# A change to a kernel

A Trainium2 kernel in raw Bass. Each change is traced through the code before it is run; then its result is given, and at the end why.

## The kernel

This version passes the check below. Parts that the changes do not touch are left out, as marked.

~~~python
from contextlib import ExitStack
import concourse.bass as bass
from concourse import mybir
F32 = mybir.dt.float32
F32R = mybir.dt.float32r
BF16 = mybir.dt.bfloat16
I32 = mybir.dt.int32
ALU = mybir.AluOpType
ACT = mybir.ActivationFunctionType
AX = mybir.AxisListType
P = 128
BANK = 512
# ... lines 13 to 15 left out
        self.engine, self.passed = engine, {}
    def wait_ge(self, *events):
        for sem, value in zip(events[::2], events[1::2]):
            if value > self.passed.get(id(sem), 0):
                self.passed[id(sem)] = value
                self.engine.wait_ge(sem, value)
class Sems:
    def __init__(self, nc, ctx):
        self.nc, self.ctx, self.back, self.n = nc, ctx, [], 0
    def take(self):
        if self.back:
            return self.back.pop(0)
        self.n += 1
        return self.ctx.enter_context(self.nc.semaphore(f"s{self.n}")), 0
# ... lines 30 to 32 left out
class Signal:
    def __init__(self, phase, *shape):
        self.sem, self.first = phase.sems.take()
        self.shape, self.made = shape, 0
        phase.signals.append(self)
    def at(self, *index):
        n = 0
        assert len(index) == len(self.shape)
        for size, i in zip(self.shape, index):
            assert 0 <= i < size
            n = n * size + i
        return self.sem, self.first + n + 1
    def up(self, *index):
        assert self.at(*index)[1] == self.first + self.made + 1, (index, self.made)
        self.made += 1
        return self.sem, 1
    def ends(self):
        return [(self.sem, self.first + self.made)]
# ... lines 51 to 54 left out
    def at(self, name):
        return super().at(self.names.index(name))
    def up(self, name):
        assert self.names[self.made] == name, (name, self.made)
        self.made += 1
        return self.sem, 1
class Loads:
    def __init__(self, phase, slots, each=1):
# ... lines 63 to 65 left out
    def at(self, n):
        sem, first = self.slots[n % len(self.slots)]
        return sem, first + 16 * self.each * (n // len(self.slots) + 1)
    def up(self, n):
        k = n % len(self.slots)
        assert self.made[k] // self.each == n // len(self.slots)
        self.made[k] += 1
        return self.slots[k][0], 16
# ... lines 74 to 78 left out
class Banks:
    def __init__(self, psum, first, n):
        self.psum, self.first, self.n, self.next = psum, first, n, 0
        self.free, self.of = {}, {}
    def take(self, *key, width=1):
        self.next = -(-self.next // width) * width
        k = self.first + self.next % self.n
        self.next += width
        self.of[key] = k
        return k
    def freed(self, k):
        return self.free.get(k, (None, 0))
    def view(self, *key):
        return self.psum[:, self.of[key], :]
def f32(ap):
    return ap.bitcast(F32)
def products(pairs):
    out = []
    for (ah, al), (bh, bl) in pairs:
        out += [(al, bh), (ah, bl), (ah, bh)]
    return out
def xattn_block(nc, dims, ins, const, out):
    B, T, D, E, M, NH, I = (dims[k] for k in ("B", "T", "D", "E", "M", "NH", "I"))
    HD, CC = D // NH, E
    CHD = CC // NH
    DT, TT, ET, MT = D // P, T // P, E // P, M // P
    assert T == BANK and D == BANK and M == 2 * BANK and HD == 32 and CHD == 16
    GH = P // HD
# ... lines 107 to 110 left out
    pe, act, dve, pool, sp = queues = [Queue(e) for e in every_engine]
    def alloc(ctx, name, shape, dt=F32):
        return ctx.enter_context(nc.sbuf_tensor(name, shape, dt))
    def allocs(ctx, name, n, shape, dt=F32):
# ... lines 115 to 123 left out
    psum = top.enter_context(nc.psum_tensor("psum", [P, 8, BANK], F32))
    def gemm(o, passes):
        for i, (lhsT, rhs) in enumerate(passes):
            last = nc.tensor.matmul(o, lhsT, rhs, start=(i == 0), stop=(i == len(passes) - 1))
        return last
    def T_(ap_pair, *idx):
        return ap_pair[0][idx], ap_pair[1][idx]
    every = slice(None)
    def tile(i, n=P):
        return slice(i * n, (i + 1) * n)
    def subtract(o, a, b):
        return nc.vector.tensor_tensor(o, a, b, ALU.subtract)
    def scaled(o, src, norm, t, r):
        return nc.vector.scalar_tensor_tensor(out=o, in0=src, scalar=norm_ws[:, norm, t:t + 1], in1=r, op0=ALU.mult,
                                              op1=ALU.mult)
    hT = alloc(top, "hT", [P, B, DT, T])
# ... lines 140 to 144 left out
    norm_ws = alloc(top, "norm_ws", [P, 4, DT])
# ... lines 146 to 165 left out
    with ExitStack() as ph:
# ... lines 167 to 171 left out
        with ExitStack() as setup:
            phase = Phase(sems)
            staging = allocs(setup, "wstage", 4, [P, D])
# ... lines 175 to 203 left out
            def setup_sp():
# ... lines 205 to 221 left out
                cols = ins["mask_cols"].rearrange("p (b t) -> p b t", b=B)
# ... lines 223 to 294 left out
                v.tensor_copy(turn_r[:, :], turn_raw[:, :]).then_inc(*prep.up("turn"))
# ... lines 296 to 307 left out
        phase = Phase(sems)
# ... lines 309 to 320 left out
        rstd = alloc(ph, "n0_rstd", [P, T])
# ... lines 322 to 328 left out
        for n, use in enumerate(turns):
            if use[0] != "S":
                load_of[use] = sum(u[0] != "S" for u in turns[n % 2:n:2]) * 2 + n % 2
        x_hi, x_lo = Signal(phase, B, DT), Signal(phase, B, DT)
# ... lines 333 to 347 left out
        mean_made, rooted, rstd_made = Signal(phase, B - 1), Signal(phase, B - 1), Signal(phase, B - 1)
# ... lines 349 to 352 left out
        def l0_sp():
            def load(kind, b, j, view, src):
                n = turn_of[kind, b, j]
                if n >= 2:
                    sp.wait_ge(*read_at(n - 2))
                nc.sync.dma_start(view(mem_in[n % 2]), src).then_inc(*mem_loaded.up(load_of[kind, b, j]))
# ... lines 359 to 361 left out
                    load("T", b, j, lambda s: s[:, :], ins["ctxT"][b, tile(f), tile(half, T)])
# ... lines 363 to 367 left out
                    src = ins["ctx"][b].rearrange("(t p) e -> p t e", p=P)[:, tile(j, MT // 4), :]
# ... lines 369 to 472 left out
                    a.activation(memT[0][:, f, tile(half, T)], mem_in[turn_of["T", b, j] % 2][:, :], ACT.Copy).then_inc(
                        *memT_hi.up(b, j))
# ... lines 475 to 554 left out
                    subtract(memT[1][:, f, tile(half, T)], mem_in[turn_of["T", b, j] % 2][:, :],
                             f32(memT[0][:, f, tile(half, T)])).then_inc(*memT_lo.up(b, j))
# ... lines 557 to 595 left out
                            v.tensor_tensor(rstd[:, :], rstd[:, :], mem_in[turn_of["S", b - 1, t] % 2][:, :],
                                            ALU.add).then_inc(*square_added.up(b - 1, t - 1))
# ... lines 598 to 641 left out
    with ExitStack() as ph:
        phase = Phase(sems)
# ... lines 644 to 646 left out
        staging = allocs(ph, "qkv_stage", 2, [P, D])
        xs = [pair(ph, f"xn{i}", [P, DT, T]) for i in range(2)]
        tmp = allocs(ph, "xn_tmp", 2, [P, T])
        square = alloc(ph, "n1_sq", [P, T])
        rstd = alloc(ph, "n1_rstd", [P, T])
# ... lines 652 to 661 left out
        steps = {b: ([("sums", ("h", B - 1)), ("finish", ("h", B - 1))] if b == 0 else [])
# ... lines 663 to 674 left out
        mean_made, rooted, rstd_made = (Signal(phase, len(norms)) for _ in range(3))
        normed0_last = Signal(phase, DT)
        scaled_x, x_hi, x_lo = (Signal(phase, B, DT) for _ in range(3))
# ... lines 678 to 730 left out
        def qkv_act():
            a = nc.scalar
            def sums(norm):
# ... lines 734 to 753 left out
            def weight(n):
                w, _, t, part = weights[n]
# ... lines 756 to 801 left out
        def qkv_dve():
            v = nc.vector
            def sums(norm):
# ... lines 805 to 824 left out
            def weight(n):
                w, _, t, part = weights[n]
# ... lines 827 to 836 left out
                v.tensor_tensor(prod[:, :], banks.view("turn", b, i), sin[:, :], ALU.mult).then_inc(*by_sin.up(b, i))
# ... lines 838 to 898 left out
        def qkv_sp():
            def load(n):
                _, name, t, part = weights[n]
                if n >= 2:
                    sp.wait_ge(*w_lo.at(n - 2))
                nc.sync.dma_start(staging[n % 2][:, :], ins[name][tile(t), tile(part, D)]).then_inc(*stage_in.up(n))
# ... lines 905 to 933 left out
    with ExitStack() as ph:
        phase = Phase(sems)
        NEG = 3 * HD
        GROUPS, N = B * DT, B * DT * GH
        PAIRS = N // 2
# ... lines 939 to 946 left out
        sums = allocs(ph, "ssums", 2, [P, T])
        ctx = allocs(ph, "sctx", 2, [P, T])
        xs = pair(ph, "cx", [P, DT, T])
        xe = allocs(ph, "cxe", 2, [P, T])
        sets, accs, outs = Banks(psum, 0, 6), Banks(psum, 6, 1), Banks(psum, 7, 1)
# ... lines 952 to 962 left out
        dense_made, dense_l, dense_set, added = (Signal(phase, B, DT, 2), Signal(phase, B, DT), Signal(phase, B, DT),
# ... lines 964 to 967 left out
        def turned_groups(n):
            return [g for g in range(GROUPS) if n == max(0, 4 * g - 2)]
# ... lines 970 to 974 left out
        def closing(n, after):
            return [p // 2 for p in out_ended(n - after) if p % 2]
        def dense_piece(n):
            b, f = divmod(n - 24, GROUPS)
            return [(b, f)] if 0 <= b < B and f < DT else []
# ... lines 980 to 987 left out
        def self_pe():
# ... lines 989 to 1004 left out
            def values(p, part):
                (b, f), h = divmod(p // 2, DT), 2 * (p % 2)
                if part == 0:
                    k = accs.take("out", p)
                    pe.wait_ge(*accs.freed(k))
                    accs.free[k] = ctx_out.at(p) + sums_out.at(p)
                k = accs.of["out", p]
                pe.wait_ge(*exped.at(2 * p + 1))
                pe.wait_ge(*v_loaded.at(b))
                pe.wait_ge(*ones_set.at())
                for j in ((0, 3), (1, 2))[part]:
                    w = T - j * P
                    cols = slice(at_of[w], at_of[w] + w)
                    for i in range(4):
                        head = (f * GH + h + i % 2) * HD
                        o = nc.tensor.matmul(psum[tile(i, HD), k, j * P:T],
                                             v_in[b % 2][:, j, head:head + HD] if i < 2 else ones[:, :],
                                             probs[(2 * p + i % 2) % 5][:, cols], start=(j == 0), stop=(j == 2),
                                             skip_group_check=True)
                o.then_inc(*out_made.up(p, part))
            def dense(b, f):
# ... lines 1026 to 1104 left out
        def self_dve():
# ... lines 1106 to 1109 left out
            for n in range(STEPS):
# ... lines 1111 to 1150 left out
                for half in range(2):
                    for g in closing(n, half):
                        cols = tile(half, T // 2)
# ... lines 1154 to 1169 left out
        def self_sp():
            def load(g):
                b, f = divmod(g, DT)
                if g >= 3:
                    sp.wait_ge(*col_made.at(GH * (g - 3) + GH - 1))
                for tile_, part, order in ((q_in[g % 3], 0, (0, 1, 0)), (k_in[g % 3], 1, (0, 0, 1))):
                    for j, hl in enumerate(order):
                        nc.sync.dma_start(f32(tile_[j * HD:(j + 1) * HD, :, :]),
                                          self_qk[b, part, f, hl, :, :].rearrange("(h r) t -> r h t", h=GH)).then_inc(
                            *loaded.up(g))
# ... lines 1180 to 1211 left out
    with ExitStack() as ph:
        KR = 3 * CHD
        HP = P // 2
        PAIRS, PAR = 2, 2
        VW = 2 * CHD
        GROUPS = B * NH // 4
        U = PAIRS * MT
        N = GROUPS * U
        GPT = P // (4 * CHD)
        SLOTS = 3
# ... lines 1222 to 1224 left out
        v_rows = alloc(ph, "xv_rows", [P, MT, 4 * CHD])
# ... lines 1226 to 1239 left out
        with ExitStack() as mid:
            phase = Phase(sems)
            wcq = pair(mid, "wcq", [P, DT, CC])
            staging = allocs(mid, "cq_stage", 4, [P, CC])
            squares = allocs(mid, "n2_sq", 2, [P, T])
            rstd = allocs(mid, "n2_rstd", B, [P, T])
# ... lines 1246 to 1251 left out
            mean_made, rooted, rstd_made = Signal(phase, B), Signal(phase, B), Signal(phase, B)
            scaled_x, x_hi, x_lo = Signal(phase, B, DT), Signal(phase, B, DT), Signal(phase, B, DT)
# ... lines 1254 to 1309 left out
            def queries_dve():
# ... lines 1311 to 1314 left out
                def halves(b):
                    for t in range(DT):
# ... lines 1317 to 1319 left out
                        scaled(tmp[t][:, :], hT[:, b, t, :], 2, t, rstd[b][:, :]).then_inc(*scaled_x.up(b, t))
# ... lines 1321 to 1323 left out
                for b in range(B):
                    for t in range(1, DT):
# ... lines 1326 to 1328 left out
                        v.tensor_tensor(rstd[b][:, :], rstd[b][:, :], squares[(b * (DT - 1) + t - 1) % 2][:, :],
                                        ALU.add).then_inc(*square_added.up(b, t - 1))
                for t in range(DT):
                    dve.wait_ge(*w_hi.at(t))
                    subtract(wcq[1][:, t, :], staging[t][:, :], f32(wcq[0][:, t, :])).then_inc(*w_lo.up(t))
                for b in range(B):
                    dve.wait_ge(*rooted.at(b))
                    v.reciprocal(rstd[b][:, :], rstd[b][:, :]).then_inc(*rstd_made.up(b))
                halves(0)
                for b in range(B):
                    if b + 1 < B:
                        halves(b + 1)
                    for i in range(ET):
                        dve.wait_ge(*q_hi.at(b, i))
                        subtract(q_out[i % 2][1][:, :], banks.view("q", b, i), f32(q_out[i % 2][0][:, :])).then_inc(
# ... lines 1344 to 1349 left out
        phase = Phase(sems)
        phase.signals += phase0.signals
        wcd = pair(ph, "wcd", [P, ET, D])
        parts = allocs(ph, "xmax", 2, [P, PAR, U])
        peaks = allocs(ph, "xpeak", 2, [P, U])
        neg = [pair(ph, f"xneg{i}", [U, P]) for i in range(2)]
        raw = allocs(ph, "xraw", 2, [P, T])
        ctx = allocs(ph, "xctx", 2, [P, T])
        sums = allocs(ph, "xsums", 2, [P, T])
# ... lines 1359 to 1364 stand in the diff
        up_w = [tuple(k[:, :, :].rearrange("p a m -> p (a m)")[:, tile(half, UP)].rearrange("p (t i) -> p t i", i=P)
                      for half in range(2)) for k in k_in[1:] + k_in[:1]]
        down_w = [(q[:, 0, :], q[:, 1, :]) for q in q_in[1:] + q_in[:1]]
        values0 = v_in[0][:, :, :, :].rearrange("p a b c -> p (a b c)")
# ... lines 1369 to 1375 stand in the diff
        FULL = GROUPS // 2
        L_MLP, V_MLP = ("l_gate", "l_up", "l_down"), ("v_gate", "v_up", "v_down")
        wcd_in, wcd_hi, wcd_lo = Loads(phase, 2), Signal(phase, ET), Signal(phase, ET)
        loaded, v_loaded, neg_in = Loads(phase, SLOTS, each=12), Loads(phase, 1), Loads(phase, 2, each=4)
        row_made, maxed = Signal(phase, N), Signal(phase, N)
        topped, peaks_turned, neg_hi, neg_lo = (Signal(phase, GROUPS) for _ in range(4))
        col_made, exped, out_made = Signal(phase, N), Signal(phase, N), Signal(phase, N // PAIRS)
        spread = Signal(phase, GROUPS)
        raw_out, compacted = Signal(phase, GROUPS), Loads(phase, 2, each=8)
# ... lines 1385 to 1402 stand in the diff
                n, range(n + LEAD, min(n + LEAD + 1, N)))
# ... lines 1404 to 1410 stand in the diff
            return [m // U for m in value_unit(n) if m % U == U - 1]
# ... lines 1412 to 1424 stand in the diff
            return early_stage[i][j][:, :].rearrange("p (t i) -> p t i", i=P), [h[:, tile(j, DT), :] for h in up_w[i]]
        def rows_of(i):
            return min(P, I - i * P)
# ... lines 1428 to 1432 left out
        def load_part(names, i, j):
            n, cols = rows_of(i), slice(i * P, i * P + rows_of(i))
# ... lines 1435 to 1437 left out
        def cross_pe():
            def row(m):
# ... lines 1440 to 1442 left out
                k = sets.take("row", m, width=2)
                pe.wait_ge(*loaded.at(g))
                pe.wait_ge(*sets.freed(k))
                for par in range(PAR):
                    rows = slice(HP * par, HP * par + KR)
                    r = nc.tensor.matmul(psum[:, k + par, :], q_in[g % SLOTS][rows, pr, tile(i)],
                                         k_in[g % SLOTS][rows, pr, tile(half, BANK)], start=True, stop=True)
                r.then_inc(*row_made.up(m))
                sets.free[k] = maxed.at(m)
            def turn(g):
# ... lines 1453 to 1458 stand in the diff
                g, u = divmod(m, U)
                t = u // PAIRS
                pe.wait_ge(*spread.at(g))
                pe.wait_ge(*v_ones.at(g % 2))
                if t == 0:
                    k = accs.take("out", g)
                    pe.wait_ge(*accs.freed(k))
                    accs.free[k] = raw_out.at(g)
                k = accs.of["out", g]
                pe.wait_ge(*exped.at(m))
                for h in range(PAIRS * PAR):
                    pr, par = divmod(h, PAR)
                    o = nc.tensor.matmul(psum[tile(h, 32), k, :], v_in[g % 2][:, t, h, :],
# ... lines 1472 to 1494 stand in the diff
                        pe.wait_ge(*early_lo.at(0, 1))
                    k = sets.take("col", n, width=2)
                    pe.wait_ge(*neg_in.at(g))
                    pe.wait_ge(*sets.freed(k))
                    for par in range(PAR):
                        rows = slice(HP * par, HP * par + KR + 2)
                        c = nc.tensor.matmul(psum[:, k + par, :], k_in[g % SLOTS][rows, pr, tile(t)],
                                             q_in[g % SLOTS][rows, pr, :], start=True, stop=True)
# ... lines 1503 to 1538 stand in the diff
                act.wait_ge(*wcd_in.at(i))
                a.activation(wcd[0][:, i, :], staging[i][:, :], ACT.Copy).then_inc(*wcd_hi.up(i))
            for n in range(-2, STEPS):
                if 0 <= n < N:
                    k = sets.of["col", n]
# ... lines 1544 to 1548 left out
                for g in ending(n):
                    act.wait_ge(*out_made.at(MT * g + MT - 1))
                    if g >= 2:
# ... lines 1552 to 1564 stand in the diff
                    stage, halves = early_part(i, j)
                    act.wait_ge(*early_in.at(3 * i + j))
                    act.wait_ge(*col_made.at(U * (GROUPS - 2 + i) - 1))
                    a.activation(halves[0], stage, ACT.Copy).then_inc(*early_hi.up(i, j))
# ... lines 1569 to 1571 left out
        def cross_dve():
            v = nc.vector
            for i in range(ET):
                dve.wait_ge(*wcd_hi.at(i))
                subtract(wcd[1][:, i, :], staging[i][:, :], f32(wcd[0][:, i, :])).then_inc(*wcd_lo.up(i))
            for n in range(-2, STEPS):
                for m in row_units(n):
                    g, u = divmod(m, U)
                    k = sets.of["row", m]
# ... lines 1581 to 1584 left out
                for g in topped_groups(n):
                    dve.wait_ge(*maxed.at(U * g + U - 1))
                    if g >= 2:
                        dve.wait_ge(*peaks_turned.at(g - 2))
# ... lines 1589 to 1595 stand in the diff
                        dve.wait_ge(*neg_in.at(g - 2))
                    v.tensor_scalar(hi[:, :], psum[0:U, k, 0:P], -1.0, None, ALU.mult).then_inc(*neg_hi.up(g))
# ... lines 1598 to 1620 stand in the diff
                pool.wait_ge(*v_loaded.at(g))
                pool.wait_ge(*v_ones.at(g % 2))
                if g >= 2:
                    pool.wait_ge(*out_made.at(MT * (g - 1) - 1))
                p.tensor_copy(v_in[g % 2][:, :, :, 0:CHD],
                              v_rows[:, :, :].rearrange("p t (h r) -> p t h r", h=4)).then_inc(*spread.up(g))
            def divide(m):
                pool.wait_ge(*compacted.at(m))
                pool.wait_ge(*inverse_in.at(m))
                p.tensor_tensor(ctx[m % 2][:, :], ctx[m % 2][:, :], sums[m % 2][:, :], ALU.mult).then_inc(*divided.up(m))
            def low(m):
                f = m % ET
                pool.wait_ge(*cs_hi.at(m))
                p.tensor_tensor(cs[1][:, f, :], ctx[m % 2][:, :], f32(cs[0][:, f, :]), ALU.subtract).then_inc(
                    *cs_lo.up(m))
            p.memset(power[:, :], -0.5).then_inc(*power_set.up())
            values(0)
# ... lines 1638 to 1664 stand in the diff
                        pool.wait_ge(*rstd_diag.at(b - 1))
                    p.tensor_tensor(rstd_t[:, :], mean_t[:, :], power[:, :], ALU.pow).then_inc(*rstd_made.up(b))
                    pool.wait_ge(*rstd_made.at(b))
                    p.tensor_tensor(staging[0][:, :].rearrange("p (t n) -> p t n", n=P),
# ... lines 1669 to 1675 stand in the diff
                for i, j in EARLY_AT.get(n - 1, []):
                    stage, halves = early_part(i, j)
                    pool.wait_ge(*early_hi.at(i, j))
# ... lines 1679 to 1681 left out
        def cross_sp():
            def load(g):
                b, i = divmod(g, NH // 4)
                f, part0 = i // GPT, (i % GPT) * 4 * CHD
                slot = g % SLOTS
                sp.wait_ge(*pads.at(slot, PAR - 1))
                if g >= SLOTS:
                    sp.wait_ge(*col_made.at(U * (g - SLOTS + 1) - 1))
                for tile_, dram, order in ((q_in[slot], cross_q, (0, 1, 0)), (k_in[slot], cross_k, (0, 0, 1))):
                    for j, hl in enumerate(order):
                        heads = dram[b, f, hl, part0:part0 + 4 * CHD, :].rearrange("(h a r) t -> a r h t", h=PAIRS, a=PAR)
                        for par in range(PAR):
                            nc.sync.dma_start(f32(tile_[HP * par + CHD * j:HP * par + CHD * (j + 1), :, :]),
                                              heads[par]).then_inc(*loaded.up(g))
            def load_values(g):
                b, i = divmod(g, NH // 4)
                if g:
                    sp.wait_ge(*spread.at(g - 1))
# ... lines 1700 to 1702 left out
            def compact(g):
                m, rows = g // 2, HP * (g % 2)
                sp.wait_ge(*raw_out.at(g))
                if g >= 2:
                    sp.wait_ge(*inverse_out.at(g - 2))
                nc.sync.dma_start(sums_t[g % 2][:, :], raw[g % 2][CHD:P:2 * CHD, :]).then_inc(*sums_in.up(g))
                if m >= 2:
                    sp.wait_ge(*cs_lo.at(m - 2))
# ... lines 1711 to 1713 left out
            def store_inverse(g):
                sp.wait_ge(*inverted.at(g))
                nc.sync.dma_start(cross_sums[g].rearrange("h (p c) -> (h p) c", c=4 * T // P),
                                  sums_t[g % 2][:, :]).then_inc(*inverse_out.up(g))
            def load_inverse(g):
                m, rows = g // 2, HP * (g % 2)
                sp.wait_ge(*inverse_out.at(g))
                nc.sync.dma_start(sums[m % 2][rows:rows + HP, :],
                                  cross_sums[g].unsqueeze(1).to_broadcast([4, CHD, T])).then_inc(*inverse_in.up(m))
            for i in range(ET):
                nc.sync.dma_start(staging[i][:, :], ins["cdense_w"][tile(i), :]).then_inc(*wcd_in.up(i))
# ... lines 1725 to 1728 left out
            load(1)
            load(2)
            for n in range(-2, STEPS):
                for g in turned_groups(n):
                    sp.wait_ge(*neg_lo.at(g))
                    for par in range(PAR):
                        for part in range(2):
                            at = HP * par + KR + part
                            row = f32(q_in[g % SLOTS][at:at + 1, :, :]).rearrange("o h (t n) -> o (h t) n", n=P)
# ... lines 1738 to 1755 stand in the diff
                    sp.wait_ge(*out_made.at(MT * (GROUPS - 1) - 1))
                    load_early(0, 2)
                    sp.wait_ge(*cs_lo.at(FULL - 2))
                    for j in range(3):
                        load_early(1, j)
            store_inverse(GROUPS - 1)
            load_inverse(GROUPS - 1)
# ... lines 1763 to 1769 left out
        LAST = B - 1
# ... lines 1771 to 1773 left out
        def expert(phase, names, units, order, prepared, ready, free, early, tails):
            J, NU = len(units), len(order)
# ... lines 1776 to 1782 left out
            down_made, added = Signal(phase, NU, DT), Signal(phase, NU, DT)
# ... lines 1784 to 1792 left out
            def like(view, n, j):
                shape = units[j][2](n).shape
                return view.rearrange("p (b n) -> p b n", b=shape[1]) if len(shape) == 3 else view
            def mlp_sp():
                for i in range(n_early, IT):
# ... lines 1798 to 1803 stand in the diff
                            *(downs_in.up(i - n_early) if j == 2 else ups_in.up(2 * (i - n_early) + j)))
            def mlp_pe():
                def down_product(m):
# ... lines 1807 to 1809 left out
                    for f in range(DT):
                        k = o_banks.take("o", m, f)
                        pe.wait_ge(*hid_lo.at(m))
                        pe.wait_ge(*o_banks.freed(k))
# ... lines 1814 to 1816 left out
                for m, (i, j) in enumerate(order):
                    n, u = rows_of(i), up_w[i % 3]
                    for part in range(2):
                        k = gu_banks.take("gu", m, part)
                        if m >= there:
                            pe.wait_ge(*ready(j))
                            pe.wait_ge(*split(i, 1))
                            pe.wait_ge(*gu_banks.freed(k))
# ... lines 1825 to 1831 left out
            def mlp_act():
                a = nc.scalar
                def weights(i):
                    for j in range(3):
# ... lines 1836 to 1840 left out
                        a.activation(halves[0], stage, ACT.Copy).then_inc(*w_hi.up(i - n_early, j))
# ... lines 1842 to 1857 left out
            def mlp_dve():
# ... lines 1859 to 1875 left out
                for m, (i, j) in enumerate(order):
# ... lines 1877 to 1880 left out
                    v.tensor_tensor(s, psum[0:n, gu_banks.of["gu", m, 1], :], s, ALU.mult).then_inc(*gated.up(m))
                    dve.wait_ge(*gated.at(m))
                    v.tensor_tensor(like(s, n, j), like(s, n, j), units[j][2](n), ALU.mult).then_inc(*masked.up(m))
# ... lines 1884 to 1901 left out
        def tail_pe(m, banks):
            if m == 1:
                pe.wait_ge(*cs_lo.at(FULL - 1))
                for f in range(DT):
                    k = banks.take("dense", f)
                    pe.wait_ge(*banks.freed(k))
                    gemm(psum[:, k, :], products([(T_(wcd, every, t, tile(f)), T_(cs, every, t, every))
                                                  for t in range(ET)])).then_inc(*last_dense.up(f))
                    banks.free[k] = last_added.at(f)
            if m == 2:
                k = banks.take("mean", width=4)
                pe.wait_ge(*last_sum.at(DT - 2))
                pe.wait_ge(*banks.freed(k))
                gemm(psum[:, k, :], [(mean_w[:, :], rstd[:, :])]).then_inc(*last_mean.up())
                banks.free[k] = last_root.at()
        def tail_act(m, banks):
# ... lines 1918 to 1924 stand in the diff
                    act.wait_ge(*last_added.at(t))
                    if t == DT - 1:
                        act.wait_ge(*last_sum.at(0))
                    a.activation(last_tmp[(t - 1) % 2][:, :] if t else rstd[:, :], hT[:, LAST, t, :],
                                 ACT.Square).then_inc(*last_square.up(t))
            if m == 2:
                act.wait_ge(*last_mean.at())
                a.activation(rstd[:, :], banks.view("mean"), ACT.Sqrt, bias=eps_col[:, 0:1]).then_inc(*last_root.up())
                for t in range(DT):
                    act.wait_ge(*last_scaled.at(t))
                    a.activation(normed(0, LAST, t), last_tmp[t % 2][:, :], ACT.Copy).then_inc(*last_hi.up(t))
        def tail_dve(m, banks):
# ... lines 1937 to 1939 left out
            if m == 1:
                for f in range(DT):
                    dve.wait_ge(*last_dense.at(f))
                    v.tensor_tensor(hT[:, LAST, f, :], hT[:, LAST, f, :], banks.view("dense", f), ALU.add).then_inc(
                        *last_added.up(f))
                for t in range(1, DT):
# ... lines 1946 to 1948 left out
                    v.tensor_tensor(rstd[:, :], rstd[:, :], last_tmp[(t - 1) % 2][:, :], ALU.add).then_inc(
                        *last_sum.up(t - 1))
            if m == 2:
                dve.wait_ge(*last_root.at())
                v.reciprocal(rstd[:, :], rstd[:, :]).then_inc(*last_inverse.up())
                dve.wait_ge(*last_inverse.at())
                for t in range(DT + 1):
                    if t < DT:
                        if t >= 2:
                            dve.wait_ge(*last_lo.at(t - 2))
                        scaled(last_tmp[t % 2][:, :], hT[:, LAST, t, :], 3, t, rstd[:, :]).then_inc(*last_scaled.up(t))
# ... lines 1960 to 1967 left out
        free = {k: exped.at(N - 1) for k in range(6)}
        free.update({6: accs.freed(6), 7: outs.freed(7)})
        phase = Phase(sems)
# ... lines 1971 to 2007 left out
def constants(T, D, NH):
# ... lines 2009 to 2014 left out
    turn = np.zeros((P, P), np.float32)
    for j in range(P):
        half = j % HD < HD // 2
        turn[j + HD // 2 if half else j - HD // 2, j] = -1.0 if half else 1.0
    at = np.arange(P)
# ... lines 2020 to 2026 left out
def kernel(**inputs):
# ... lines 2028 to 2040 left out
    B, D, T = arrays["xT"].shape
    M, E = arrays["ctx"].shape[1:]
# ... lines 2043 to 2053 left out
~~~

## The check

Each version is built for the chip and then run in the instruction-level simulator with its race detector on. The run must end, and the outputs must be finite and agree with the reference within bounds. A version can fail by a data race, a semaphore race, a deadlock, NaN or inf, wrong values, a read of memory that it has not written, or a refusal by the build. The simulator fills memory that was never written with NaN and refuses most reads of bytes that still belong to an earlier tile.

## Change 1, to the kernel above

~~~diff
--- before.py
+++ after.py
@@ -1359,6 +1359,7 @@
         cs = pair(ph, "cctx", [P, ET, T])
         staging = allocs(ph, "cd_stage", 2, [P, D])
         rstd = alloc(ph, "n3_rstd", [P, T])
+        up_first = alloc(ph, "up_first", [P, D])
         sums_t = allocs(ph, "xsums_t", 2, [P, 4 * T // P])
         mean_t, rstd_t, power = (alloc(ph, f"n3_{name}", [P, TT]) for name in ("mean", "root", "power"))
         UP = 2 * DT * P
@@ -1369,7 +1370,7 @@
         up_stage = [flat.rearrange("p (t i) -> p t i", i=P) for flat in (
             values0[:, 0:D], values0[:, D:2 * D], ctx[0][:, :], sums[0][:, :])]
         down_stage = staging
-        early_stage = [(staging[0], staging[1], values0[:, 0:D]), (ctx[0], sums[0], values0[:, D:2 * D])]
+        early_stage = [(v_rows[:, :, :].rearrange("p t w -> p (t w)"), up_first, values0[:, 0:D]), (ctx[0], sums[0], values0[:, D:2 * D])]
         inner = ph.enter_context(ExitStack())
         probs = allocs(inner, "xprobs", 4, [P, 2 * T])
         sets, accs, outs = Banks(psum, 0, 6), Banks(psum, 6, 1), Banks(psum, 7, 1)
@@ -1385,18 +1386,17 @@
         sums_in, inverted = Loads(phase, 2), Signal(phase, GROUPS)
         inverse_out, inverse_in = Loads(phase, 2), Loads(phase, 2, each=2)
         divided, cs_hi, cs_lo = (Signal(phase, FULL) for _ in range(3))
-        dense_made, added = Signal(phase, B, DT), Signal(phase, B, DT)
+        dense_made, added = Signal(phase, B - 1, DT, 2), Signal(phase, B - 1, DT, 2)
         square, square_sum = Signal(phase, B - 1, DT), Signal(phase, B - 1, DT - 1)
         mean_made, mean_out, rstd_made = Signal(phase, B - 1), Signal(phase, B - 1), Signal(phase, B - 1)
         rstd_diag, rstd_spread = Signal(phase, B - 1), Signal(phase, B - 1)
-        power_set = Signal(phase)
+        power_set, rstd_out, times_rstd = Signal(phase), Signal(phase, B - 1), Signal(phase, B - 1, DT)
         scaled_x, x_hi, x_lo = Signal(phase, B - 1, DT), Signal(phase, B - 1, DT), Signal(phase, B - 1, DT)
         EARLY = 2
         early_in, first_up = Loads(phase, 3 * EARLY), Signal(phase, 2)
         early_hi, early_lo = Signal(phase, EARLY, 3), Signal(phase, EARLY, 3)
-        LEAD = U + 6
+        LEAD = U + 7
         STEPS = N + 2
-        NORM_AT = 4 * U + 21
         EARLY_AT = {N - 20: [(0, 0)], N - 19: [(0, 1)], N - 10: [(0, 2)], N - 9: [(1, 0)], N - 8: [(1, 1)], N - 7: [(1, 2)]}
         def row_units(n):
             return {-2: range(U), -1: range(U, U + 2), 0: range(U + 2, LEAD + 1)}.get(
@@ -1404,7 +1404,9 @@
         def topped_groups(n):
             return [g for g in range(GROUPS) if n == max(-2, U * g + U - 1 - LEAD)]
         def turned_groups(n):
-            return [g for g in range(GROUPS) if n == max(-1, U * g + U - LEAD + 1)]
+            return [g for g in range(GROUPS) if n == max(-1, U * g - 6)]
+        def negated_groups(n):
+            return [g for g in range(GROUPS) if n == max(-1, U * g - 5)]
         def value_unit(n):
             return [n - 2] if 0 <= n - 2 < N and n % PAIRS == PAIRS - 1 else []
         def ending(n):
@@ -1412,13 +1414,13 @@
         def closing(n, after):
             return [g // 2 for g in ending(n - after) if g % 2]
         def dense_piece(n):
-            b, f = divmod(n - 4 * U - 20, 4 * U)
-            return [(b, f)] if 0 <= b < B and f < DT else []
+            b, p = divmod(n - 5 * U - 4, 4 * U)
+            return [(b, p // 4, p // 2 % 2)] if 0 <= b < B - 1 and p < 16 and p % 2 == 0 else []
         def spread_group(n):
             g, u = divmod(n, U)
             return [g + 1] if u == 4 and g + 1 < GROUPS else []
-        def norm_step(n, *after):
-            return [(b, i) for b in range(B - 1) for i, k in enumerate(after) if n == 4 * U * b + NORM_AT + k]
+        def norm_step(n, *steps):
+            return [(b, i) for b in range(B - 1) for i, k in enumerate(steps) if n == 4 * U * b + k]
         def early_part(i, j):
             if j == 2:
                 return early_stage[i][j][:, :], list(down_w[i])
@@ -1453,6 +1455,7 @@
                 k = outs.take("peaks", g)
                 pe.wait_ge(*topped.at(g))
                 pe.wait_ge(*outs.freed(k))
+                pe.wait_ge(*halves_free.get(0, ()))
                 nc.tensor.transpose(psum[0:U, k, 0:P], peaks[g % 2][:, :], ident[:, :]).then_inc(*peaks_turned.up(g))
                 outs.free[k] = neg_lo.at(g)
             def values(m):
@@ -1472,23 +1475,23 @@
                                          probs[(m - 1 + pr) % 4][:, tile(par, T)], start=(t == 0), stop=(t == MT - 1),
                                          skip_group_check=True)
                 o.then_inc(*out_made.up(m // PAIRS))
-            first = {}
+            first, halves_free = {}, {}
             first_passes = [products([(T_(up_w[0], every, part * DT + t, every), (normed(0, 0, t), normed(1, 0, t)))
                                       for t in range(DT)]) for part in range(2)]
             first_products = [(part, i) for part in range(2) for i in range(3 * DT)]
             for n in range(-2, STEPS):
                 for m in row_units(n):
                     row(m)
-                for g in turned_groups(n):
-                    turn(g)
+                rows_done = n + LEAD >= N
                 for m in value_unit(n):
-                    values(m)
+                    if not rows_done:
+                        values(m)
                 if 0 <= n < N:
                     g, u = divmod(n, U)
                     t, pr = divmod(u, PAIRS)
                     if "hidden" in first:
                         sets.next += 2 * (sets.next % 6 == 0)
-                    elif n >= N - 16 and sets.next % 6 == 0:
+                    elif n >= N - 18 and sets.next % 6 == 0:
                         first["hidden"] = sets.take("hidden", width=2)
                         pe.wait_ge(*sets.freed(first["hidden"]))
                         pe.wait_ge(*x_lo.at(0, DT - 1))
@@ -1503,36 +1506,43 @@
                     c.then_inc(*col_made.up(n))
                     sets.free[k] = exped.at(n)
                     if "hidden" in first:
-                        for part, i in first_products[:2]:
+                        for part, i in first_products[:4 * (n % 2 == 0)]:
                             u = nc.tensor.matmul(psum[:, part, :], *first_passes[part][i], start=(i == 0),
                                                  stop=(i == 3 * DT - 1))
                             if i == 3 * DT - 1:
                                 u.then_inc(*first_up.up(part))
-                        del first_products[:2]
-                for b, f in dense_piece(n):
-                    k = outs.take("dense", b, f)
+                        del first_products[:4 * (n % 2 == 0)]
+                for m in value_unit(n):
+                    if rows_done:
+                        values(m)
+                for g in turned_groups(n):
+                    turn(g)
+                for b, f, half in dense_piece(n):
+                    cols = tile(half, T // 2)
                     pe.wait_ge(*cs_lo.at(b * ET + ET - 1))
                     pe.wait_ge(*wcd_lo.at(ET - 1))
-                    pe.wait_ge(*outs.freed(k))
-                    gemm(psum[:, k, :], products([(T_(wcd, every, t, tile(f)), T_(cs, every, t, every))
-                                                  for t in range(ET)])).then_inc(*dense_made.up(b, f))
-                    outs.free[k] = added.at(b, f)
+                    pe.wait_ge(*outs.freed(outs.first))
+                    pe.wait_ge(*halves_free.get(half, ()))
+                    gemm(psum[:, outs.first, cols], products([(T_(wcd, every, t, tile(f)), T_(cs, every, t, cols))
+                                                              for t in range(ET)])).then_inc(*dense_made.up(b, f, half))
+                    halves_free[half] = added.at(b, f, half)
                 if n == N - 1:
                     assert first["hidden"] == 0 and not first_products
-                for b, _ in norm_step(n, 8):
+                for b, _ in norm_step(n, 104):
                     k = outs.take("mean", b)
                     pe.wait_ge(*square_sum.at(b, DT - 2))
+                    pe.wait_ge(*added.at(b, DT - 1, 1))
                     pe.wait_ge(*outs.freed(k))
                     for j in range(TT):
                         m = nc.tensor.matmul(psum[:, k, j:j + 1], rstd[:, tile(j)], mean_w[:, 0:1], start=True, stop=True)
                     m.then_inc(*mean_made.up(b))
                     outs.free[k] = mean_out.at(b)
-                for b, _ in norm_step(n, 13):
+                for b, _ in norm_step(n, 108):
                     k = outs.take("rstd", b)
                     pe.wait_ge(*rstd_diag.at(b))
                     pe.wait_ge(*outs.freed(k))
                     gemm(psum[:, k, :], [(mean_w[:, :], staging[0][:, :])]).then_inc(*rstd_spread.up(b))
-                    outs.free[k] = scaled_x.at(b, DT - 1)
+                    outs.free[k] = rstd_out.at(b)
         def cross_act():
             a = nc.scalar
             for i in range(ET):
@@ -1552,13 +1562,16 @@
                         act.wait_ge(*compacted.at(g // 2 - 1))
                         act.wait_ge(*sums_in.at(g - 2))
                     a.activation(raw[g % 2][:, :], accs.view("out", g), ACT.Copy).then_inc(*raw_out.up(g))
-                for m in closing(n, 13):
+                for m in closing(n, 15):
                     b, f = divmod(m, ET)
                     act.wait_ge(*divided.at(m))
                     if b:
-                        act.wait_ge(*dense_made.at(b - 1, DT - 1))
+                        act.wait_ge(*dense_made.at(b - 1, DT - 1, 1))
                     a.activation(cs[0][:, f, :], ctx[m % 2][:, :], ACT.Copy).then_inc(*cs_hi.up(m))
-                for b, t in norm_step(n, 15, 16, 18, 19):
+                for b, _ in norm_step(n, 109):
+                    act.wait_ge(*rstd_spread.at(b))
+                    a.activation(rstd[:, :], outs.view("rstd", b), ACT.Copy).then_inc(*rstd_out.up(b))
+                for b, t in norm_step(n, 112, 114, 118, 120):
                     act.wait_ge(*scaled_x.at(b, t))
                     a.activation(normed(0, b, t), staging[t % 2][:, :], ACT.Copy).then_inc(*x_hi.up(b, t))
                 for i, j in EARLY_AT.get(n, []):
@@ -1589,7 +1602,7 @@
                     v.tensor_reduce(peaks[g % 2][:, :].rearrange("p (a u) -> p a u", a=PAR),
                                     parts[g % 2][:, :, :].rearrange("p a (u h) -> p a u h", h=2), AX.X,
                                     ALU.max).then_inc(*topped.up(g))
-                for g in turned_groups(n):
+                for g in negated_groups(n):
                     k, (hi, lo) = outs.of["peaks", g], neg[g % 2]
                     dve.wait_ge(*peaks_turned.at(g))
                     if g >= 2:
@@ -1598,23 +1611,19 @@
                     dve.wait_ge(*neg_hi.at(g))
                     v.scalar_tensor_tensor(out=lo[:, :], in0=psum[0:U, k, 0:P], scalar=-1.0, in1=f32(hi[:, :]),
                                            op0=ALU.mult, op1=ALU.subtract).then_inc(*neg_lo.up(g))
-                for b, f in dense_piece(n - 1):
-                    dve.wait_ge(*dense_made.at(b, f))
-                    v.tensor_tensor(hT[:, b, f, :], hT[:, b, f, :], outs.view("dense", b, f), ALU.add).then_inc(
-                        *added.up(b, f))
-                for g in ending(n - 5):
+                for b, f, half in dense_piece(n - 1):
+                    cols = tile(half, T // 2)
+                    dve.wait_ge(*dense_made.at(b, f, half))
+                    v.tensor_tensor(hT[:, b, f, cols], hT[:, b, f, cols], psum[:, outs.first, cols], ALU.add).then_inc(
+                        *added.up(b, f, half))
+                for g in ending(n - 8):
                     invert(g)
-                for b, _ in norm_step(n, 9):
+                for b, _ in norm_step(n, 105):
                     dve.wait_ge(*mean_made.at(b))
                     if b:
                         dve.wait_ge(*rstd_made.at(b - 1))
                     v.tensor_scalar(mean_t[:, :], outs.view("mean", b)[:, 0:TT], EPS, 1.0 / D ** 2, ALU.add,
                                     ALU.mult).then_inc(*mean_out.up(b))
-                for b, t in norm_step(n, 14, 15, 17, 18):
-                    dve.wait_ge(*rstd_spread.at(b))
-                    if t >= 2:
-                        dve.wait_ge(*x_lo.at(b, t - 2))
-                    scaled(staging[t % 2][:, :], hT[:, b, t, :], 3, t, outs.view("rstd", b)).then_inc(*scaled_x.up(b, t))
         def cross_pool():
             p = nc.gpsimd
             def values(g):
@@ -1638,27 +1647,27 @@
             for n in range(-2, STEPS):
                 for g in spread_group(n):
                     values(g)
-                for m in closing(n, 12):
+                for m in closing(n, 14):
                     divide(m)
-                for m in closing(n, 13):
+                for m in closing(n, 15):
                     low(m)
-                for b, t in norm_step(n, 3, 5, 6):
+                for b, t in norm_step(n, 88, 92, 96, 100):
+                    h = hT[:, b, t, :]
+                    pool.wait_ge(*added.at(b, t, 1))
+                    if t == 0 and b:
+                        pool.wait_ge(*times_rstd.at(b - 1, DT - 1))
+                    elif t == 1:
+                        pool.wait_ge(*(x_lo.at(b - 1, DT - 1) if b else wcd_lo.at(ET - 1)))
+                    elif t == DT - 1:
+                        pool.wait_ge(*square_sum.at(b, 0))
+                    p.tensor_tensor(staging[(t - 1) % 2][:, :] if t else rstd[:, :], h, h, ALU.mult).then_inc(
+                        *square.up(b, t))
+                for b, t in norm_step(n, 97, 101, 102):
                     pool.wait_ge(*square.at(b, t + 1))
                     if t:
                         pool.wait_ge(*square_sum.at(b, t - 1))
                     p.tensor_tensor(rstd[:, :], rstd[:, :], staging[t % 2][:, :], ALU.add).then_inc(*square_sum.up(b, t))
-                for b, t in norm_step(n, 0, 1, 2, 4):
-                    h = hT[:, b, t, :]
-                    pool.wait_ge(*added.at(b, t))
-                    if t == 0 and b:
-                        pool.wait_ge(*mean_made.at(b - 1))
-                    elif t == 1 and not b:
-                        pool.wait_ge(*wcd_lo.at(ET - 1))
-                    elif t == DT - 1:
-                        pool.wait_ge(*square_sum.at(b, 0))
-                    p.tensor_tensor(staging[(t - 1) % 2][:, :] if t else rstd[:, :], h, h, ALU.mult).then_inc(
-                        *square.up(b, t))
-                for b, _ in norm_step(n, 10):
+                for b, _ in norm_step(n, 106):
                     pool.wait_ge(*mean_out.at(b))
                     pool.wait_ge(*power_set.at())
                     if b:
@@ -1669,7 +1678,17 @@
                                     ident[:, :].unsqueeze(1).to_broadcast([P, TT, P]),
                                     rstd_t[:, :].unsqueeze(2).to_broadcast([P, TT, P]), ALU.mult).then_inc(
                         *rstd_diag.up(b))
-                for b, t in norm_step(n, 16, 17, 19, 20):
+                for b, t in norm_step(n, 110, 112, 115, 118):
+                    pool.wait_ge(*rstd_out.at(b))
+                    if t >= 2:
+                        pool.wait_ge(*x_lo.at(b, t - 2))
+                    p.tensor_tensor(staging[t % 2][:, :], hT[:, b, t, :], rstd[:, :], ALU.mult).then_inc(
+                        *times_rstd.up(b, t))
+                for b, t in norm_step(n, 111, 113, 117, 119):
+                    pool.wait_ge(*times_rstd.at(b, t))
+                    p.tensor_scalar(staging[t % 2][:, :], staging[t % 2][:, :], norm_ws[:, 3, t:t + 1], 1.0, ALU.mult,
+                                    ALU.mult).then_inc(*scaled_x.up(b, t))
+                for b, t in norm_step(n, 114, 116, 120, 121):
                     pool.wait_ge(*x_hi.at(b, t))
                     p.tensor_tensor(normed(1, b, t), staging[t % 2][:, :], f32(normed(0, b, t)), ALU.subtract).then_inc(
                         *x_lo.up(b, t))
@@ -1738,18 +1757,18 @@
                             nc.sync.dma_start(row, f32(neg[g % 2][part][tile(par, U // 2), :])).then_inc(*neg_in.up(g))
                 for g in ending(n):
                     compact(g)
-                    if g + SLOTS < GROUPS:
-                        load(g + SLOTS)
-                for g in ending(n - 7):
+                for g in ending(n - 9):
                     store_inverse(g)
-                for g in ending(n - 9):
+                for g in ending(n - 11):
                     load_inverse(g)
                 if 0 <= n < N:
                     g, u = divmod(n, U)
                     if u == 0 and g + 1 < GROUPS:
                         load_values(g + 1)
+                    if u == U - 1 and g + SLOTS < GROUPS:
+                        load(g + SLOTS)
                 if n == N - 22:
-                    sp.wait_ge(*x_lo.at(B - 2, DT - 1))
+                    sp.wait_ge(*spread.at(GROUPS - 1))
                     load_early(0, 0)
                     load_early(0, 1)
                 if n == N - 14:
@@ -1798,6 +1817,7 @@
                     for j in range(3):
                         if i < 2 * n_early:
                             sp.wait_ge(*split(n_early - 1, 2))
+                            sp.wait_ge(*x_lo.at(LAST - 1, DT - 1))
                         elif i >= 2:
                             sp.wait_ge(*split(i - 2, j))
                         nc.sync.dma_start(*load_part(names, i, j)).then_inc(
@@ -1918,7 +1938,7 @@
             a = nc.scalar
             if m == 0:
                 act.wait_ge(*divided.at(FULL - 1))
-                act.wait_ge(*dense_made.at(LAST - 1, DT - 1))
+                act.wait_ge(*dense_made.at(LAST - 1, DT - 1, 1))
                 a.activation(cs[0][:, ET - 1, :], ctx[(FULL - 1) % 2][:, :], ACT.Copy).then_inc(*cs_hi.up(FULL - 1))
             if m == 1:
                 for t in range(DT):
~~~

### Trace

1. Diff, in order:
   - `up_first` adds [P, 512] fp32, 2 KiB per partition.
   - `early_stage[0]` moves from `staging` to `v_rows` and `up_first`.
   - `dense_made`/`added` become (B-1, DT, 2); `rstd_out` and `times_rstd` are new.
   - `LEAD` goes from U+6 to U+7.
   - `turned_groups` becomes `max(-1, U*g - 6)`; new `negated_groups` is `max(-1, U*g - 5)`.
   - `dense_piece` yields half-width pieces; `norm_step` takes absolute offsets.
   - PE: `turn` waits on `halves_free[0]`; values, turn and dense are reordered; dense writes column halves of bank 7; mean at 104, spread at 108; 4 early products on even n.
   - ACT: `closing` 15, a copy of the spread bank into `rstd`, `x_hi` at 112 to 120.
   - DVE: negation on `negated_groups`, half adds, `invert` 8 steps after the ending, scaling removed.
   - Pool: squares at 88 to 100, sums, multiplication by `rstd`, a `tensor_scalar`, `x_lo` up to 121.
   - SP: loads at u == U-1, later inverse traffic, `spread` wait before the early loads.
   - MLP SP waits on `x_lo`; the tail ACT index gains a third part.

2. Sizes. M = 1024 gives MT = 8, so U = 2*8 = 16. D = 512 with HD = 32 gives NH = 16; CHD = 16 gives E = 256, so ET = 2. B is not printed. The self phase spaces its dense pieces by GROUPS = 4B while a batch takes 16 units, which fits B = 4: N = 256, GROUPS = 16, FULL = 8. The space total cannot be formed; growth is 2 KiB.

3. Early staging. `v_rows` holds 8*64 = 512 words, the same as a `[P, D]` stage. Its last reader is the pool copy for group 15, at n = 16*14+4 = 228. SP waits `spread.at(GROUPS - 1)` at N-22 = 234 before `load_early(0, 0)`. `up_first` has no earlier user in the printed lines. Closed by that wait.

4. LEAD. Rows are 0..15 at n=-2, 16 and 17 at -1, 18..23 at 0, then `n + 23`. At n=1 that is 24, so no unit is skipped. `topped_groups` gives 16g-8: group 1 at n=8, where row 8+23 = 31 is its last. Group 0 is topped at -2. Consistent.

5. Set banks. Each n takes a slot for row(n+23) and then col(n), over three slots of width 2. The column's slot was last row(n+22)'s, so PE waits `maxed.at(n+22)`, which DVE makes in iteration n-1. The row's slot was col(n-2)'s, freed by `exped`. No cycle here.

6. Slot loads. `load(g+3)` now runs at n = 16g+15 and waits `col_made.at(16g+15)`. Row 16g+48 is first needed at n = 16g+25. In time, and the old slot contents have been used.

7. Inverse chain for group g: ending 16g+17, invert 16g+25, store 16g+26, load 16g+28. For odd g, divide is at 16g+31 and the high and low halves at 16g+32. With g = 3 that ends at 80, and dense for batch 0 begins at 84. For m = 6 (g = 13) `cs_lo` comes at 240, before SP's wait at 242. Ordered.

8. Norm chain for b=0: the last dense piece is at 98, added at 99; square 3 at 100, sums to 102, mean 104, diag 106, spread 108, copy 109, `x_lo` 121. For b = 2 this ends at 249, below 256. The early products wait `x_lo.at(0, 3)`, long done with B = 4. `rstd` is rewritten by the copy only after `rstd_spread`, which follows the diag and the mean. Pool's next square into `rstd` waits `times_rstd`. The new Pool operands are SBUF, and `outs.view("rstd", b)` is read by ACT only, so Pool never touches PSUM.

9. Bank 7 with halves. Dense (0,0,0) is at n=84 and its add is in DVE iteration 85. Dense (0,0,1) is at n=86 and waits `outs.freed(7)` and `halves_free.get(1, ())`, neither of which is `added.at(0,0,0)`. Does anything else order it? PE's column 86 waits `maxed.at(108)`, which DVE makes at the start of iteration 85, before the add. So PE's write of columns 256..511 is unordered with DVE's read of columns 0..255 in the same bank. The Trainium skill's PSUM page counts disjoint columns of one bank and quadrant as a collision if they coincide. The bytes differ, and whether they meet in time depends on the schedule: a possible fault.

10. Bank 7 with turn. `turned_groups` hits n = 16*6-6 = 90 for g=6. `dense_piece(90)`: divmod(90-84, 64) = (0, 6), with p < 16 and even, so the result is (0, 1, 1). Both fall in the same PE iteration, turn first. `turn(6)` ends with `outs.free[k] = neg_lo.at(g)`, k = 7. Dense then executes `pe.wait_ge(*outs.freed(outs.first))`, so PE stops at `neg_lo.at(6)` inside n=90.

11. Who raises `neg_lo(6)`? DVE, under `for g in negated_groups(n)`, at n = 16*6-5 = 91. In DVE iteration 91 `for m in row_units(n)` comes first, with m = 91+23 = 114. The lines of its body are partly left out, but it reads the row's set bank and makes `maxed(114)`, which needs row 114's matmul.

12. Where is row 114 issued? In PE at the head of iteration 91, by `row(m)`. Could it have been issued sooner? `row_units(90)` gives only 113, so no. PE cannot reach 91 while it waits at 90. The cycle is: PE dense(0,1,1) waits `neg_lo(6)`; DVE's negation sits behind row 114's reduction; that waits for PE's row 114, which sits behind dense(0,1,1).

13. Could the `Queue` class skip the wait? It does so only if `passed` already covers the value. PE's earlier waits on this semaphore reach at most `neg_lo.at(5)`. The seventh increment is new, so the wait is emitted. Before the change PE turned and DVE negated at the same n = 16g-5, while dense ran at 84 to 87, clear of 75 and 91; the later turn and the longer dense window create the meeting. It does not depend on B, since group 6 exists for B ≥ 2.

14. Other meetings. For g=5 the turn is at 74, outside 84..98. Batch 1 repeats the clash at n = 154, p = 6, g = 10. Mean at 104 and spread at 108 miss the turn at 106, whose `neg_lo` arrives at 107 without needing PE past 107. These are not reached.

15. Weighing. The bank overlap from n=86 is unordered but touches different columns and needs coincidence in time. The stop at n=90 occurs on every schedule. The forecast is a deadlock between PE and DVE, with the bank conflict as the less likely first report.

Verdict before the run: it deadlocks (chance of passing: 3 in 100).

### Result

The version failed with a data race.

~~~text
PsumBankConflict: PSUM bank conflict (core 0): PE WRITE(psum) and the earlier DVE READ(psum) both use PSUM bank 7, partitions 0-31, and nothing orders them: the earlier instruction is DVE instruction #1162 and engine PE is only synchronized with DVE instructions through #1161.
Prior Instruction I-13246 : DVE TensorTensor wait:S[s38]>=589 out=[dt.float32@hT_set:[[8192, 128], [1, 256]]] in=[dt.float32@hT_set:[[8192, 128], [1, 256]], dt.float32@psum_set+3584:[[4096, 128], [1, 256]]] op=AluOpType.add  update:S[s39]++1
Current Instruction I-10661 :  PE Matmult out=[dt.float32@psum_set+3840:[[4096, 128], [1, 256]]] in=[dt.float32r@cctx_hi_set+256:[[1024, 128], [1, 256]], dt.float32r@wcd_lo_set:[[1024, 128], [1, 128]]] start_tensor_calc=True stop_tensor_calc=False tile_size=(128, 128) tile_position=(0, 0) 
~~~

## Trying a fix

Step 9 found this fault: the DVE read is the `added` half at `psum_set+3584`, the PE write the next dense half at `+3840`, both in bank 7. Step 10's stop at n=90 must go too. A repair needs one bank-wide release through `outs.free`, and `turn` on a step without a dense piece.

~~~diff
--- before.py
+++ after.py
@@ -1405,7 +1405,7 @@
             return [g for g in range(GROUPS) if n == max(-2, U * g + U - 1 - LEAD)]
         def turned_groups(n):
+            return [g for g in range(GROUPS) if n == max(-1, U * g - 7)]
+        def negated_groups(n):
             return [g for g in range(GROUPS) if n == max(-1, U * g - 6)]
-        def negated_groups(n):
-            return [g for g in range(GROUPS) if n == max(-1, U * g - 5)]
         def value_unit(n):
             return [n - 2] if 0 <= n - 2 < N and n % PAIRS == PAIRS - 1 else []
@@ -1456,5 +1456,4 @@
                 pe.wait_ge(*topped.at(g))
                 pe.wait_ge(*outs.freed(k))
-                pe.wait_ge(*halves_free.get(0, ()))
                 nc.tensor.transpose(psum[0:U, k, 0:P], peaks[g % 2][:, :], ident[:, :]).then_inc(*peaks_turned.up(g))
                 outs.free[k] = neg_lo.at(g)
@@ -1476,5 +1475,5 @@
                                          skip_group_check=True)
                 o.then_inc(*out_made.up(m // PAIRS))
-            first, halves_free = {}, {}
+            first = {}
             first_passes = [products([(T_(up_w[0], every, part * DT + t, every), (normed(0, 0, t), normed(1, 0, t)))
                                       for t in range(DT)]) for part in range(2)]
@@ -1523,8 +1522,7 @@
                     pe.wait_ge(*wcd_lo.at(ET - 1))
                     pe.wait_ge(*outs.freed(outs.first))
-                    pe.wait_ge(*halves_free.get(half, ()))
                     gemm(psum[:, outs.first, cols], products([(T_(wcd, every, t, tile(f)), T_(cs, every, t, cols))
                                                               for t in range(ET)])).then_inc(*dense_made.up(b, f, half))
-                    halves_free[half] = added.at(b, f, half)
+                    outs.free[outs.first] = added.at(b, f, half)
                 if n == N - 1:
                     assert first["hidden"] == 0 and not first_products
~~~

Each user of bank 7 now waits for the previous reader. Dense at 88 is added in DVE iteration 89, whose row PE issues before `turn(6)`; dense at 90 needs the negation in DVE iteration 90, whose row is also already issued. `turn(7)` at 105 waits for `mean_out` in DVE iteration 105, which sits behind `invert(5)` but needs no later PE step. No memory is added. A second fault in the rebuilt norm chain or early loads is the main risk. Chance of passing: 74 in 100.

The patched version passed the check.

The run confirms that the message is gone and that no deadlock or second fault shows; a chip was not tried. The patch cures the fault: every printed user of bank 7 in this phase now goes through `outs.free`. It gives up PE filling one half while DVE adds the other, but keeps the half-width pieces. The move of `turn` and the negation by one step was not run alone. The try's "needs" is too strong. A dense piece could wait for the last add of both halves instead. By the printed lines, moving only the negation to `U * g - 6` would also remove the stop at n=90, since PE issues row 113 before `turn(6)` there; neither was run.

## Why change 1 failed

The PSUM page of the Trainium skill gives the deciding rule: accesses by two engines to one bank and quadrant need an order, disjoint columns included. Before the change, each full-width dense piece waited `outs.freed(k)` and left `outs.free[k] = added.at(b, f)`, so the next user of bank 7 waited for the add. The change keeps that event in `halves_free[half]`, so the piece for one half no longer waits for the add that reads the other.

By that page an overlap on the chip raises `PSUM_COLLISION`, and a colliding reader mostly gets wrong data. Whether these two meet in time was not run.

The trace in hindsight. Step 9 found the exact pair and correctly stopped PE's knowledge at `maxed(108)`. It then called this "a possible fault" that depends on the schedule. Step 15 repeated that with "needs coincidence in time" and ranked the deadlock first.

The detector asks for an ordering edge, not for coincidence, and neither the waits nor the queues supply one here. The printed code also gives the rank, since PE issues the n=86 piece before the n=90 piece at which steps 10 to 13 stop it.

The deadlock of those steps stands on the printed lines, but was not run. The patched version avoids it: `turn(6)` is at 89 and its negation in DVE iteration 90, whose row 113 PE issues at the head of its own iteration 90, before the dense piece. Step 13 is wrong to blame a later turn: `turn(6)` moved from n=91 to n=90, one step earlier, though behind the column within its step. The stop comes from that turn sharing a step with a dense piece while its negation stays at 91. Step 14 omits the third meeting, group 14 at n=218. B = 4, inferred in step 2, is confirmed by the `hT` row of 8192 words in the message.

To carry over. When parts of one PSUM bank get separate free events, check that every access is ordered, directly or through other waits, against the accesses of other engines to the same bank and quadrant, the other columns included. Rank a missing order as a certain failure of this check, and place it by issue position against any later deadlock.
